# A change to a kernel

A Trainium2 kernel in Tile for eight cores. Each change is traced through the code before it is run; then its result is given, and at the end why.

## The inputs

From the reference program:

~~~python
kernel_name = 'mk_recurrent_d1_jaxref_r8_ce0326'
~~~

The reference program's inputs, by name, type and shape, before any split over the cores:

~~~text
L0_attn_x: bfloat16 [16, 256, 128]
L0_attn_x_r: bfloat16 [1, 1, 128]
L0_attn_x_w: bfloat16 [1, 1, 128]
L0_attn_x_k: bfloat16 [1, 1, 128]
L0_attn_x_v: bfloat16 [1, 1, 128]
L0_attn_x_a: bfloat16 [1, 1, 128]
L0_attn_x_g: bfloat16 [1, 1, 128]
L0_attn_W_r: bfloat16 [128, 128]
L0_attn_W_w: bfloat16 [128, 128]
L0_attn_W_k: bfloat16 [128, 128]
L0_attn_W_v: bfloat16 [128, 128]
L0_attn_W_a: bfloat16 [128, 128]
L0_attn_W_g: bfloat16 [128, 128]
L0_attn_W_out: bfloat16 [128, 128]
L0_attn_b_out: bfloat16 [128]
L0_attn_gn_w: bfloat16 [128]
L0_attn_gn_b: bfloat16 [128]
L0_ffn_Wg: bfloat16 [4, 128, 4]
L0_ffn_bg: bfloat16 [4, 4]
L0_ffn_W1: bfloat16 [4, 128, 512]
L0_ffn_b1: bfloat16 [4, 512]
L0_ffn_W2: bfloat16 [4, 512, 128]
L0_ffn_b2: bfloat16 [4, 128]
~~~

## The kernel

This version passes the check below.

~~~python
import ml_dtypes
import numpy as np
from concourse import mybir
from concourse.libnrt import PhysicalAddress, get_dma_mask_from_physical, logical_to_physical_core_id
A = mybir.AluOpType
F = mybir.ActivationFunctionType
ET = mybir.EngineType
X = mybir.AxisListType.X
bf16 = mybir.dt.bfloat16
f32 = mybir.dt.float32
i32 = mybir.dt.int32
P = 128
T = 4
E = 4
C = 4
R = 4
PRE = "L0_attn_"
FFN = "L0_ffn_"
MIX = ["x_k", "x_w", "x_a", "x_v", "x_r", "x_g"]
WN = ["W_k", "W_w", "W_a", "W_v", "W_r", "W_g", "W_out"]
JK, JW, JA, JV, JR, JG = range(6)
N_WARM = 6
HEAD = [(0, 0, (0, 1)), (0, 0, (2, 3)), (0, 1, (0, 1)), (0, 1, (2, 3))] + [(1, None, (c,)) for c in range(4)]
ITEMS = [
    HEAD
    + [(2, None, (c,)) for c in range(4)]
    + [(3, 0, (0, 1)), (3, 0, (2, 3)), (3, 1, (0, 1)), (3, 1, (2, 3))]
] * 4
ITEMS[3] = ITEMS[3][:14] + [(3, 12, (0, 1, 2, 3)), (3, 13, (0, 1, 2, 3))]
def _tiles(hf):
    return range(T) if hf is None else (hf - 10,) if hf >= 10 else (2 * hf, 2 * hf + 1)
def input_shard_spec():
    return {"L0_attn_x": (("core_a", "core_b", "hbm"), None, None)}
def _bc(ap, dim, n):
    u = ap.unsqueeze(dim)
    shape = list(u.shape)
    shape[dim] = n
    return u.broadcast_to(shape)
def kernel(tc, ins, outs):
    nc = tc.nc
    ident_np = np.eye(P, dtype=np.float32)
    blk = np.kron(np.eye(16, dtype=np.float32), np.full((8, 8), 0.125, np.float32))
    cst_np = np.concatenate([ident_np, ident_np - blk, blk], axis=1).astype(ml_dtypes.bfloat16)
    cst_d = nc.inline_tensor(cst_np, name="cst_tab")
    sel_np = np.zeros((4, 2, 2, 256), np.float32)
    for c in range(C):
        sel_np[c, c // 2, c % 2, :] = 1.0
    sel_d = nc.inline_tensor(sel_np.reshape(4, 1024).astype(ml_dtypes.bfloat16), name="sel_tab")
    sl3_np = np.kron(np.eye(4, dtype=np.float32), np.ones((1, P), np.float32))
    sl3_d = nc.inline_tensor(sl3_np.astype(ml_dtypes.bfloat16), name="sl3_tab")
    exp_np = np.zeros((P, T, P), np.float32)
    for t in range(T):
        for d in range(P):
            exp_np[16 * t + d // 8, t, d] = 1.0
    exp_d = nc.inline_tensor(exp_np.reshape(P, T * P).astype(ml_dtypes.bfloat16), name="exp_tab")
    with (
        tc.sbuf_pool(name="const", bufs=1) as cp,
        tc.sbuf_pool(name="work", bufs=1) as wp,
        tc.sbuf_pool(name="hm", bufs=5) as hp,
        tc.sbuf_pool(name="rt", bufs=2) as rp,
        tc.psum_pool(name="ph", bufs=4) as ph,
        tc.psum_pool(name="py", bufs=2) as py,
        tc.psum_pool(name="pc", bufs=1) as pc,
    ):
        with tc.manual_schedule(engines={ET.PE, ET.Activation, ET.DVE, ET.SP, ET.Pool}):
            res = _body(tc, ins, cst_d, exp_d, sel_d, sl3_d, cp, wp, hp, rp, ph, py, pc)
            _gather(tc, outs[0], res, wp)
def _body(tc, ins, cst_d, exp_d, sel_d, sl3_d, cp, wp, hp, rp, ph, py, pc):
    nc = tc.nc
    v, g, s, pe = nc.vector, nc.gpsimd, nc.scalar, nc.tensor
    x_t = cp.tile([P, T, P], bf16, name="x_t")
    cst = cp.tile([P, 3 * P], bf16, name="cst")
    ident, img, blk8 = cst[:, 0:P], cst[:, P : 2 * P], cst[:, 2 * P : 3 * P]
    w1 = cp.tile([P, E, 512], bf16, name="w1")
    w2 = cp.tile([P, E, C, P], bf16, name="w2")
    vecb = cp.tile([P, P], bf16, name="vecb")
    vecm = cp.tile([P, P], bf16, name="vecm")
    bgp = cp.tile([P, R * E], bf16, name="bgp")
    b2x = cp.tile([P, T, P], bf16, name="b2x")
    b2y = cp.tile([P, T, P], bf16, name="b2y")
    cwa = cp.tile([P, P], bf16, name="cwa")
    ctk = cp.tile([P, T, P], f32, name="ctk")
    bop = cp.tile([P, P], bf16, name="bop")
    wg = cp.tile([P, R, E], bf16, name="wg")
    ones = cp.tile([P, P], bf16, name="ones")
    wz = cp.tile([P, 512], bf16, name="wz")
    sel = cp.tile([P, 2, 512], bf16, name="sel")
    sel3 = cp.tile([P, 512], bf16, name="sel3")
    wt = [cp.tile([P, 1, P], bf16, name=f"wt{j}") for j in range(7)]
    W1, W2 = ins[FFN + "W1"], ins[FFN + "W2"]
    nc.sync.dma_start(out=x_t[:], in_=ins["L0_attn_x"][:, :, :].flatten().rearrange("(p t d) -> p t d", p=P, t=T))
    s.dma_start(out=cst[:], in_=cst_d[:, :])
    v.memset(wz[:], 0.0)
    g.memset(sel3[:], 0.0)
    v.memset(vecb[:], 0.0)
    v.memset(sel[:], 0.0)
    v.memset(b2x[:], 0.0)
    v.memset(bop[:], 0.0)
    v.memset(vecm[:], 0.0)
    s.dma_start(out=vecb[0:16, :], in_=ins[FFN + "b1"][:, :].rearrange("e (c f) -> (e c) f", c=C))
    nc.sync.dma_start(out=sel[0:4, :, :], in_=sel_d[:, :].rearrange("k (j n) -> k j n", j=2))
    nc.sync.dma_start(out=w1[:, 0, :], in_=W1[0, :, :])
    nc.sync.dma_start(out=w2[:, 0, :, :], in_=W2[0, :, :].rearrange("(c f) h -> f c h", c=C))
    nc.sync.dma_start(out=w1[:, 1:4, :], in_=W1[1:4, :, :].rearrange("e h f -> h e f"))
    for e in range(1, E):
        nc.sync.dma_start(out=w2[:, e, :, :], in_=W2[e, :, :].rearrange("(c f) h -> f c h", c=C))
    for j, n in enumerate(MIX[4:] + ["gn_w", "gn_b"]):
        src = ins[PRE + n]
        nc.sync.dma_start(out=vecm[4 + j : 5 + j, :], in_=src[0, :, :] if j < 2 else src[:].unsqueeze(0))
    for j, n in enumerate(WN[0:3]):
        nc.sync.dma_start_transpose(out=wt[j][:], in_=ins[PRE + n][:, :])
    for t in range(T):
        nc.sync.dma_start(out=b2x[4 * t : 4 * t + 4, t, :], in_=ins[FFN + "b2"][:, :])
    for j, n in enumerate(WN[3:]):
        nc.sync.dma_start_transpose(out=wt[3 + j][:], in_=ins[PRE + n][:, :])
    expm = cp.tile([P, T, P], bf16, name="expm")
    nc.sync.dma_start(out=expm[:], in_=exp_d[:, :].rearrange("p (t d) -> p t d", t=T))
    nc.sync.dma_start(out=sel3[12:16, :], in_=sl3_d[:, :])
    nc.sync.dma_start(out=bop[0:1, :], in_=ins[PRE + "b_out"][:].unsqueeze(0))
    g.memset(bgp[:], 0.0)
    g.dma_start(out=wg[:], in_=ins[FFN + "Wg"][:, :, :].rearrange("r h e -> h r e"))
    g.dma_start(out=bgp[0:1, :], in_=ins[FFN + "bg"][:, :].flatten().unsqueeze(0))
    for j, n in enumerate(MIX[:4]):
        g.dma_start(out=vecm[j : j + 1, :], in_=ins[PRE + n][0, :, :])
    eps = cp.tile([P, 1], f32, name="eps")
    v.memset(eps[:], 1e-5)
    v.memset(ones[:], 0.0)
    v.memset(ones[0:1, :], 1.0)
    thr = cp.tile([P, E, E], f32, name="thr")
    v.memset(thr[:], 1e-37)
    for e in range(E):
        if e:
            v.memset(thr[:, e, 0:e], 0.0)
        v.memset(thr[:, e, e : e + 1], 3e38)
    cw_pad = [cp.tile([P, P], bf16, name=f"cwp{i}") for i in range(2)]
    for t_ in cw_pad:
        g.memset(t_[:], 0.0)
    g.memset(cwa[:], 0.0)
    g.memset(b2y[:], 0.0)
    for r in range(R):
        for t in range(T):
            q = 16 * r + 4 * t
            nc.sync.dma_start(out=b2y[q : q + 4, t, :], in_=ins[FFN + "b2"][:, :])
    for i in range(N_WARM):
        hw = ph.tile([P, 512], f32, name="h")
        pe.matmul(hw[:], lhsT=wz[:, 0:P], rhs=wz[:], start=True, stop=True)
    st = wp.tile([P, T, 6], f32, name="st")
    mv = wp.tile([P, T, 2], f32, name="mv")
    sd = wp.tile([P, T], f32, name="sd")
    rs = wp.tile([P, T], f32, name="rs")
    xn = wp.tile([P, T, P], bf16, name="xn")
    curb = pc.tile([P, T, P], f32, name="cur")
    cur = [curb[:, 0:2, :], curb[:, 2:4, :]]
    xseq = wp.tile([P, 2, 257], bf16, name="xseq")
    g.memset(xseq[:, :, 0:1], 0.0)
    def stats(hf):
        for t in (2 * hf, 2 * hf + 1):
            v.bn_stats(out=st[:, t, :], in_=x_t[:, t, :])
        for t in (2 * hf, 2 * hf + 1):
            v.bn_aggr(out=mv[:, t, :], in_=st[:, t, :])
        k = slice(2 * hf, 2 * hf + 2)
        s.activation(out=sd[:, k], in_=mv[:, k, 1], func=F.Sqrt, bias=eps[:])
    def recip(hf):
        k = slice(2 * hf, 2 * hf + 2)
        v.reciprocal(out=rs[:, k], in_=sd[:, k])
    def norm1(t):
        v.tensor_scalar(
            out=xn[:, t, :], in0=x_t[:, t, :], scalar1=mv[:, t, 0:1], scalar2=rs[:, t : t + 1],
            op0=A.subtract, op1=A.mult,
        )
    def normT(t):
        pe.matmul(curb[:, t, :], lhsT=xn[:, t, :], rhs=ident, start=(t == 0), stop=False, skip_group_check=True)
    curTs = {}
    def cast(r, hf):
        if hf == 0:
            curTs[r] = hp.tile([P, T, P], bf16, name="curT", bufs=2)
        v.tensor_copy(curTs[r][:, 2 * hf : 2 * hf + 2, :], cur[hf])
    b1t = cp.tile([P, 16], f32, name="b1t")
    hts, hms, ys = {}, {}, {}
    biased = set()
    def ht():
        return ph.tile([P, 512], f32, name="h")
    def bias1(r, k):
        h = hts[r, k] = ht()
        biased.add((r, k))
        pe.matmul(h[:], lhsT=vecb[:], rhs=sel[:, k % 2, :] if k < 8 else sel3[:], start=True, stop=False, skip_group_check=True)
    def seed(r, k):
        e, hf, cs = ITEMS[r][k]
        h = hts[r, k] = ht()
        biased.add((r, k))
        b = e * C + cs[0]
        n = len(cs)
        v.tensor_copy(h[:].rearrange("f (c n) -> f c n", c=n), _bc(b1t[:, b : b + n], 2, 512 // n))
    def mm1(r, k):
        e, hf, cs = ITEMS[r][k]
        pre_b = (r, k) in biased
        apart = k == 0 and not pre_b
        if not pre_b:
            hts[r, k] = [ht(), ht()] if apart else ht()
        curT = curTs[r]
        for i, c in enumerate(cs):
            h = hts[r, k][i] if apart else hts[r, k]
            if hf is None:
                o, rhs = h[:], curT[:].rearrange("h t p -> h (t p)")
            else:
                tl = _tiles(hf)
                w = P * len(tl)
                o = h[:, 0:w] if apart else h[:, w * i : w * i + w]
                rhs = curT[:, tl[0] : tl[-1] + 1, :].rearrange("h t p -> h (t p)")
            pe.matmul(
                o, lhsT=w1[:, e, c * P : (c + 1) * P], rhs=rhs, start=not pre_b, stop=True, skip_group_check=pre_b
            )
    def act(r, k):
        e, hf, cs = ITEMS[r][k]
        h = hts.pop((r, k))
        hm = hms[r, k] = hp.tile([P, 512], bf16, name="hm")
        if (r, k) in biased:
            s.activation(out=hm[:], in_=h[:], func=F.Gelu_apprx_tanh)
            return
        w = 512 // len(cs)
        for i, c in enumerate(cs):
            s.activation(
                out=hm[:, w * i : w * i + w], in_=h[i][:, 0:w] if isinstance(h, list) else h[:, w * i : w * i + w], func=F.Gelu_apprx_tanh,
                bias=b1t[:, e * C + c : e * C + c + 1],
            )
    def mm2(r, k):
        e, hf, cs = ITEMS[r][k]
        hm = hms.pop((r, k))
        key = (r, e, hf if e == 3 else None)
        fresh = key not in ys
        if fresh:
            ys[key] = pc.tile([P, T, P], f32, name="yt", tag="cur") if hf == 12 else ph.tile([P, T, P], f32, name="h") if hf == 13 else py.tile([P, T, P], f32, name="y")
        y = ys[key]
        tiles = _tiles(hf)
        for i, c in enumerate(cs):
            for j, t in enumerate(tiles):
                col = (len(tiles) * P * i if hf is not None else 0) + j * P
                pe.matmul(
                    y[:, t, :], lhsT=hm[:, col : col + P], rhs=w2[:, e, c, :],
                    start=fresh, stop=(c == C - 1), skip_group_check=True,
                )
                fresh = False
    lgs = {}
    def logits(r, hf):
        if hf == 0:
            lgs[r] = pc.tile([P, T, E], f32, name="lg", tag="m")
            pe.matmul(
                lgs[r][:], lhsT=ones[:], rhs=_bc(bgp[:, r * E : (r + 1) * E], 1, T),
                start=True, stop=False, skip_group_check=True,
            )
        for t in (2 * hf, 2 * hf + 1):
            pe.matmul(
                lgs[r][:, t, :], lhsT=curTs[r][:, t, :], rhs=wg[:, r, :], start=False, stop=(t == T - 1),
                skip_group_check=True,
            )
    rt = {}
    def router1(r):
        l = rp.tile([P, T, E], f32, name="l")
        v.tensor_copy(l[:], lgs.pop(r)[:])
        d = rp.tile([P, T, E, E], f32, name="d")
        v.tensor_tensor(out=d[:], in0=_bc(l[:], 2, E), in1=_bc(l[:], 3, E), op=A.subtract)
        gt = rp.tile([P, T, E * E], f32, name="gt")
        v.tensor_tensor(
            out=gt[:], in0=d[:].rearrange("p t e f -> p t (e f)"),
            in1=_bc(thr[:].rearrange("p e f -> p (e f)"), 1, T), op=A.is_ge,
        )
        rk = rp.tile([P, T, E], f32, name="rk")
        v.tensor_reduce(out=rk[:], in_=gt[:].rearrange("p t (e f) -> p t e f", e=E), axis=X, op=A.add)
        m2 = rp.tile([P, T, E], f32, name="m2")
        v.tensor_scalar(out=m2[:], in0=rk[:], scalar1=1.5, scalar2=0.5, op0=A.is_lt, op1=A.mult)
        ml = rp.tile([P, T, E], f32, name="ml")
        v.tensor_tensor(out=ml[:], in0=m2[:], in1=l[:], op=A.mult)
        sm = rp.tile([P, T], f32, name="sm")
        v.tensor_reduce(out=sm[:], in_=ml[:], axis=X, op=A.add)
        df = rp.tile([P, T, E], f32, name="df")
        v.tensor_tensor(out=df[:], in0=l[:], in1=_bc(sm[:], 2, E), op=A.subtract)
        rt[r] = (df, m2)
    cws = {}
    def router2(r):
        df, m2 = rt.pop(r)
        th = rp.tile([P, T, E], f32, name="th")
        s.activation(out=th[:], in_=df[:], func=F.Tanh)
        cw = cws[r] = rp.tile([P, T, E], f32, name="cw")
        v.scalar_tensor_tensor(out=cw[:], in0=th[:], scalar=1.0, in1=m2[:], op0=A.add, op1=A.mult)
        c16 = cw[:].rearrange("p t e -> p (t e)")
        if r < R - 1:
            v.tensor_copy(cw_pad[r % 2][:, 0 : T * E], c16)
            g.tensor_copy(cwa[:, 16 * r : 16 * r + 16], c16)
        else:
            v.tensor_copy(cwa[:, 16 * r : 16 * r + 16], c16)
    def zmul(r, e, hf=None):
        y = ys.pop((r, e, hf))
        k = slice(0, T) if hf is None else slice(2 * hf, 2 * hf + 2)
        z = rp.tile([P, T, P], bf16, name="z", bufs=4)
        v.tensor_tensor(out=z[:, k, :], in0=y[:, k, :], in1=_bc(cws[r][:, k, e], 2, P), op=A.mult)
        return z
    def add(a, b):
        o = rp.tile([P, T, P], bf16, name="a2", bufs=3)
        v.tensor_tensor(out=o[:], in0=a[:], in1=b[:], op=A.add)
        return o
    def tr_acc(hf, z):
        for t in (2 * hf, 2 * hf + 1):
            pe.matmul(
                curb[:, t, :], lhsT=z[:, t, :], rhs=ident, start=False, stop=False, skip_group_check=True
            )
    cwt = {}
    def cwT(r):
        p = pc.tile([P, P], f32, name="cwtp", tag="m" if r < R - 1 else "cur")
        pe.matmul(p[:], lhsT=(cw_pad[r % 2] if r < R - 1 else cwa)[:], rhs=ident, start=True, stop=True)
        o = cwt[r] = rp.tile([P, P], bf16, name="cwt")
        M["cwtp"] = p
        if r < R - 1:
            v.tensor_copy(o[:], p[:])
    def cwt3():
        v.tensor_copy(cwt[R - 1][:], M["cwtp"][:])
    def b2acc(r, hf):
        for t in (2 * hf, 2 * hf + 1):
            pe.matmul(
                curb[:, t, :], lhsT=b2x[:, t, :], rhs=cwt[r][:], start=False, stop=False, skip_group_check=True
            )
    M = {}
    def xcopy(hf):
        for t in (2 * hf, 2 * hf + 1):
            g.tensor_copy(xseq[:, :, 1 + t : 257 : 4], curTs[0][:, t, :].rearrange("h (s p) -> h s p", s=2))
    xms = {}
    def xdiff():
        xx = M["xx"] = wp.tile([P, 512], bf16, name="xx")
        g.tensor_tensor(
            out=xx[:].rearrange("d (s n) -> d s n", s=2), in0=xseq[:, :, 0:256], in1=xseq[:, :, 1:257], op=A.subtract
        )
    def xmix(a, b):
        for j in range(a, b):
            xm0 = wp.tile([P, 512], bf16, name="xmt", bufs=6)
            v.tensor_scalar(out=xm0[:], in0=M["xx"][:], scalar1=M["vt"][:, j : j + 1], scalar2=None, op0=A.mult)
            xm = xms[j] = wp.tile([P, 512], bf16, name=f"xm{j}")
            g.tensor_tensor(
                out=xm[:].rearrange("d (s n) -> d s n", s=2), in0=xm0[:].rearrange("d (s n) -> d s n", s=2),
                in1=xseq[:, :, 1:257], op=A.add,
            )
    def vecs():
        vtm = pc.tile([P, P], bf16, name="vtm", tag="m")
        pe.transpose(vtm[:], vecm[:], ident)
        vt = M["vt"] = cp.tile([P, 8], f32, name="vt")
        v.tensor_copy(vt[:, 0:6], vtm[:, 0:6])
        v.tensor_scalar(out=vt[:, 6:8], in0=vtm[:, 6:8], scalar1=0.25, scalar2=None, op0=A.mult)
        xmix(0, 3)
    bo2 = wp.tile([P, P], bf16, name="bo2")
    def proj(j, pt):
        pe.matmul(pt[:], lhsT=wt[j][:, 0, :], rhs=xms[j][:], start=True, stop=True)
        return pt
    def ptanh(name, pt, scale, dt_):
        o = M[name] = wp.tile([P, 512], dt_, name=name)
        s.activation(out=o[:], in_=pt[:], func=F.Tanh, scale=scale)
    def vproj():
        pt = proj(JV, pc.tile([P, 512], f32, name="vpj", tag="m"))
        uv = M["uv"] = wp.tile([P, 512], f32, name="uv")
        v.scalar_tensor_tensor(out=uv[:], in0=pt[:], scalar=0.25, in1=M["kk"][:], op0=A.mult, op1=A.mult)
    def ucalc():
        u = M["u"] = wp.tile([P, 512], f32, name="u")
        v.scalar_tensor_tensor(out=u[:], in0=M["ta"][:], scalar=1.0, in1=M["uv"][:], op0=A.add, op1=A.mult)
    def decay():
        dec = M["dec"] = wp.tile([P, 2, 256], f32, name="dec")
        v.tensor_scalar(
            out=dec[:].rearrange("d s n -> d (s n)"), in0=M["tw"][:], scalar1=-0.5, scalar2=0.5, op0=A.mult, op1=A.add
        )
        v.memset(dec[:, :, 0:1], 0.0)
    def scan():
        sc = M["sc"] = wp.tile([P, 512], f32, name="sc")
        v.tensor_tensor_scan(
            out=sc[:], data0=M["dec"][:].rearrange("d s n -> d (s n)"), data1=M["u"][:], initial=0.0,
            op0=A.mult, op1=A.add,
        )
    def mcalc():
        m = M["m"] = wp.tile([P, 512], bf16, name="m")
        v.scalar_tensor_tensor(out=m[:], in0=M["tr"][:], scalar=1.0, in1=M["sc"][:], op0=A.add, op1=A.mult)
    def mcenter():
        mcp = pc.tile([P, 512], f32, name="mcp", tag="m")
        pe.matmul(mcp[:], lhsT=img, rhs=M["m"][:], start=True, stop=True)
        mc = M["mc"] = wp.tile([P, 512], bf16, name="mc")
        v.tensor_copy(mc[:], mcp[:])
        sq = M["sq"] = wp.tile([P, 512], bf16, name="sq")
        v.tensor_tensor(out=sq[:], in0=mc[:], in1=mc[:], op=A.mult)
    def var():
        vp = pc.tile([P, T, 16], f32, name="vp", tag="m")
        for t in range(T):
            pe.matmul(
                vp[:, t, :], lhsT=M["sq"][:, P * t : P * t + P], rhs=blk8[:, 0:P:8], start=(t == 0), stop=(t == T - 1),
                skip_group_check=True,
            )
        ve = wp.tile([P, 64], f32, name="ve")
        v.tensor_scalar(
            out=ve[:], in0=vp[:].rearrange("p t g -> p (t g)"), scalar1=0.00064, scalar2=None, op0=A.add
        )
        hi = wp.tile([P, 64], i32, name="hi")
        v.tensor_scalar(out=hi[:], in0=ve[:].bitcast(i32), scalar1=1, scalar2=None, op0=A.logical_shift_right)
        y0 = wp.tile([P, 64], f32, name="y0")
        v.tensor_scalar(
            out=y0[:].bitcast(i32), in0=hi[:], scalar1=-1.0, scalar2=float(0x5F3759DF), op0=A.mult, op1=A.add
        )
        M["ve"], M["y0"] = ve, y0
        newton(0)
        newton(1)
    def newton(it):
        y0, ve = M["y0"], M["ve"]
        q1 = wp.tile([P, 64], f32, name="q1")
        g.tensor_tensor(out=q1[:], in0=y0[:], in1=y0[:], op=A.mult)
        q2 = wp.tile([P, 64], f32, name="q2")
        g.tensor_tensor(out=q2[:], in0=q1[:], in1=ve[:], op=A.mult)
        q3 = wp.tile([P, 64], f32, name="q3")
        g.tensor_scalar(out=q3[:], in0=q2[:], scalar1=-0.5, scalar2=1.5, op0=A.mult, op1=A.add)
        y1 = M["y0"] = wp.tile([P, 64], f32, name="y1")
        out = y1[:] if it == 0 else rpad[:, 0:64]
        g.tensor_tensor(out=out, in0=q3[:], in1=y0[:], op=A.mult)
    rpad = wp.tile([P, P], bf16, name="rpad")
    g.memset(rpad[:], 0.0)
    rtT = wp.tile([P, P], bf16, name="rtT")
    def rsT():
        rp_ = pc.tile([P, P], bf16, name="rsp", tag="m")
        pe.transpose(rp_[:], rpad[:], ident)
        v.tensor_copy(rtT[:], rp_[:])
    def rexp():
        re_ = M["re"] = pc.tile([P, T, P], f32, name="rexp", tag="m")
        for t in range(T):
            pe.matmul(
                re_[:, t, :], lhsT=expm[:, t, :], rhs=rtT[:], start=(t == 0), stop=(t == T - 1), skip_group_check=True
            )
    def gnorm():
        mn = wp.tile([P, 512], bf16, name="mn")
        v.tensor_tensor(out=mn[:], in0=M["re"][:].rearrange("d t p -> d (t p)"), in1=M["mc"][:], op=A.mult)
        mn2 = M["mn2"] = wp.tile([P, 512], bf16, name="mn2")
        g.tensor_scalar(
            out=mn2[:], in0=mn[:], scalar1=M["vt"][:, 6:7], scalar2=M["vt"][:, 7:8], op0=A.mult, op1=A.add
        )
    def gate():
        q = M["q"] = wp.tile([P, 512], bf16, name="q")
        g.tensor_tensor(out=q[:], in0=M["tgp"][:], in1=M["mn2"][:], op=A.mult)
    def gate1():
        tgp = M["tgp"] = wp.tile([P, 512], bf16, name="tgp")
        g.tensor_scalar(out=tgp[:], in0=M["tg"][:], scalar1=1.0, scalar2=None, op0=A.add)
    def wout():
        sp = pc.tile([P, T, P], f32, name="sp", tag="m")
        pe.matmul(sp[:], lhsT=ones[:], rhs=_bc(bo2[:], 1, T), start=True, stop=False, skip_group_check=True)
        for t in range(T):
            pe.matmul(
                sp[:, t, :], lhsT=M["q"][:, t:512:4], rhs=wt[6][:, 0, :], start=False, stop=(t == T - 1),
                skip_group_check=True,
            )
        M["s2"] = sp
    def misc0():
        v.tensor_scalar(out=bo2[:], in0=bop[:], scalar1=0.5, scalar2=None, op0=A.mult)
    hooks = {
        (0, 4): [vecs],
        (0, 7): [lambda: xmix(3, 6)],
        (1, 1): [misc0, decay],
        (1, 5): [vproj, ucalc],
        (1, 8): [scan],
        (2, 1): [mcenter],
        (2, 3): [var],
        (2, 11): [rsT],
        (3, 2): [rexp, gate1],
        (3, 5): [gnorm, cwt3],
        (3, 7): [gate],
    }
    boundary = {
        0: [(JK, "kk", 1.0, f32), (JW, "tw", 0.5, f32), (JA, "ta", 0.5, f32)],
        1: [(JR, "tr", 0.5, bf16)],
        2: [(JG, "tg", 0.5, bf16)],
    }
    cwt_at = {0: 7, 1: 7, 2: 8, 3: 4}
    stats(0)
    stats(1)
    vtb = pc.tile([P, P], bf16, name="vtb", tag="m")
    pe.transpose(vtb[:], vecb[:], ident)
    bias1(0, 0)
    bias1(0, 1)
    recip(0)
    norm1(0)
    norm1(1)
    normT(0)
    normT(1)
    v.tensor_copy(b1t[:], vtb[:, 0:16])
    recip(1)
    norm1(2)
    cast(0, 0)
    norm1(3)
    mm1(0, 0)
    normT(2)
    normT(3)
    cast(0, 1)
    mm1(0, 1)
    bias1(0, 2)
    bias1(0, 3)
    mm1(0, 2)
    mm1(0, 3)
    logits(0, 0)
    logits(0, 1)
    xcopy(0)
    xcopy(1)
    xdiff()
    router1(0)
    fin = wp.tile([P, T, P], bf16, name="fin")
    pre1 = wp.tile([P, T, P], f32, name="pre1")
    pre2 = wp.tile([P, T, P], f32, name="pre2")
    res = wp.tile([P, T, P], bf16, name="res")
    thf = wp.tile([P, T, P], bf16, name="thf")
    vv = wp.tile([P, T, P], bf16, name="vv")
    tv = wp.tile([P, T, P], bf16, name="tv")
    def finish1(hf):
        y = ys.pop((R - 1, 3, hf))
        for t in _tiles(hf):
            v.scalar_tensor_tensor(
                out=fin[:, t, :], in0=y[:, t, :], scalar=cws[R - 1][:, t, 3:4], in1=pre2[:, t, :], op0=A.mult, op1=A.add
            )
    def fvv(hf, s2):
        k = slice(2 * hf, 2 * hf + 2)
        v.tensor_tensor(out=vv[:, k, :], in0=fin[:, k, :], in1=s2, op=A.mult)
    def ftanh(q):
        s.activation(out=thf[:, q, :], in_=fin[:, q, :], func=F.Tanh, scale=0.5)
    def fres1(hf):
        k = slice(2 * hf, 2 * hf + 2)
        v.scalar_tensor_tensor(
            out=tv[:, k, :], in0=thf[:, k, :], scalar=1.0, in1=vv[:, k, :], op0=A.add, op1=A.mult
        )
    def fres2(hf):
        k = slice(2 * hf, 2 * hf + 2)
        v.tensor_tensor(out=res[:, k, :], in0=tv[:, k, :], in1=x_t[:, k, :], op=A.add)
    def fp_b2():
        fp = M["fp"] = pc.tile([P, T, P], f32, name="finp", tag="cur")
        for t in range(T):
            pe.matmul(
                fp[:, t, :], lhsT=cwt[R - 1][:], rhs=b2y[:, t, :], start=(t == 0), stop=(t == T - 1), skip_group_check=True
            )
    for r in range(R):
        last = r == R - 1
        nb = boundary.get(r, ())
        pts = []
        def more_proj(n):
            while len(pts) < min(n, len(nb)):
                pts.append(proj(nb[len(pts)][0], ht()))
        for k in range(16):
            act(r, k)
            if k == (6 if r == 0 else 4):
                router2(r)
            mm2(r, k)
            if k + 4 < 16:
                if not last or k + 4 < 14:
                    mm1(r, k + 4)
            if last and k == 11:
                bias1(r, 15)
            if last and k in (11, 12):
                mm1(r, k + 3)
            if last and k == 13:
                wout()
            if k == (6 if r == 0 else 5):
                z0 = zmul(r, 0)
                if last:
                    z0c = wp.tile([P, T, P], f32, name="z0c")
                    g.tensor_tensor(out=z0c[:], in0=ctk[:], in1=z0[:], op=A.add)
            if k == cwt_at[r]:
                cwT(r)
            if k == 7 and not last:
                z1 = zmul(r, 1)
                acc = rp.tile([P, T, P], bf16, name="a1", bufs=2)
                (g if r == 1 else v).tensor_tensor(out=acc[:], in0=z0[:], in1=z1[:], op=A.add)
            if last and k == 6:
                fp_b2()
            if last and k == 7:
                v.tensor_tensor(out=pre1[:], in0=M["fp"][:], in1=z0c[:], op=A.add)
                y1 = ys.pop((r, 1, None))
                zz = wp.tile([P, T, P], f32, name="zz")
            if last and k == 10:
                seed(r, k + 4)
            if last and k in (7, 10):
                for t in (0, 1) if k == 7 else (2, 3):
                    v.scalar_tensor_tensor(
                        out=zz[:, t, :], in0=y1[:, t, :], scalar=cws[r][:, t, 1:2], in1=pre1[:, t, :],
                        op0=A.mult, op1=A.add,
                    )
            if last and k == 11:
                y = ys.pop((r, 2, None))
                for t in range(T):
                    v.scalar_tensor_tensor(
                        out=pre2[:, t, :], in0=y[:, t, :], scalar=cws[r][:, t, 2:3], in1=zz[:, t, :],
                        op0=A.mult, op1=A.add,
                    )
            if k == 11 and not last:
                y2 = ys.pop((r, 2, None))
                z2 = rp.tile([P, T, P], bf16, name="z", bufs=4)
                a2 = rp.tile([P, T, P], bf16, name="a2", bufs=2)
                def z2mul(k):
                    v.tensor_tensor(
                        out=z2[:, k, :], in0=y2[:, k, :], in1=_bc(cws[r][:, k, 2], 2, P), op=A.mult
                    )
                def a2add(k):
                    v.tensor_tensor(out=a2[:, k, :], in0=acc[:, k, :], in1=z2[:, k, :], op=A.add)
                z2mul(slice(0, 2))
                a2add(slice(0, 2))
            if not last:
                if k == 13:
                    b2acc(r, 0)
                    b2acc(r, 1)
                    more_proj(2)
                    z3a = zmul(r, 3, 0)
                    z2mul(slice(2, 4))
                    tr_acc(0, a2)
                    tr_acc(0, z3a)
                    cast(r + 1, 0)
                    a2add(slice(2, 4))
                if k == 15:
                    more_proj(3)
                    for pt, (j, name, sc_, dt_) in zip(pts, nb):
                        ptanh(name, pt, sc_, dt_)
                    z3b = zmul(r, 3, 1)
                    mm1(r + 1, 0)
                    tr_acc(1, a2)
                    tr_acc(1, z3b)
                    cast(r + 1, 1)
                    mm1(r + 1, 1)
                    logits(r + 1, 0)
                    bias1(r + 1, 2)
                    mm1(r + 1, 2)
                    logits(r + 1, 1)
                    if r == 0:
                        bias1(r + 1, 3)
                    mm1(r + 1, 3)
                    g.tensor_tensor(out=ctk[:], in0=(xn if r == 0 else ctk)[:], in1=a2[:], op=A.add)
                    for hf, z3 in ((0, z3a), (1, z3b)):
                        q = slice(2 * hf, 2 * hf + 2)
                        g.tensor_tensor(out=ctk[:, q, :], in0=ctk[:, q, :], in1=z3[:, q, :], op=A.add)
                    if r == 1:
                        mcalc()
                    router1(r + 1)
            else:
                if k == 13:
                    finish1(0)
                if k == 15:
                    s2b = wp.tile([P, 2, P], bf16, name="s2b")
                    ftanh(slice(0, 2))
                    fvv(0, M["s2"][:, 0:2, :])
                    finish1(12)
                    s.copy(out=s2b[:], in_=M["s2"][:, 2:4, :])
                    ftanh(slice(2, 3))
                    fres1(0)
                    fres2(0)
                    finish1(13)
                    ftanh(slice(3, 4))
                    fvv(1, s2b[:])
                    fres1(1)
                    fres2(1)
            for f in hooks.get((r, k), ()):
                f()
    return res
def _gather(tc, out, res, wp):
    nc = tc.nc
    every = wp.tile([P, 8, T, P], bf16, name="every")
    ov = out[:, :, :].flatten().rearrange("(r p t d) -> p r t d", r=8, p=P, t=T)
    near, far = slice(1, 4), slice(4, 8)
    with tc.collective(replica_groups=[list(range(8))], shared_outs=[every[:]], sems=4) as cc:
        for arm in tc.SwitchCoreId([ET.Pool, ET.SP]):
            rank = arm.logical % 8
            base = arm.logical - rank
            phys = [logical_to_physical_core_id(base + r, arm.node_id_4) for r in range(8)]
            masks = [get_dma_mask_from_physical(phys[r], phys[0]) for r in range(8)]
            if rank == 0:
                cc.wait_entry_barrier(synchronizes=[every[:]])
            for hf in range(2):
                k = slice(2 * hf, 2 * hf + 2)
                if rank == 0:
                    nc.sync.dma_start(out=ov[:, 0, k, :], in_=res[:, k, :])
                    for gi, grp in enumerate((near, far)):
                        n = sum(bin(m).count("1") for m in masks[grp])
                        cc.wait_inc(cc.sems[2 * hf + gi], n, acquire=[every[:, grp, k, :]])
                        nc.sync.dma_start(out=ov[:, grp, k, :], in_=every[:, grp, k, :])
                else:
                    pa = PhysicalAddress.from_phys(phys[0], node_id=arm.node_id_4)
                    cc.remote_dma(
                        every[:, rank, k, :], res[:, k, :], remote_sem=cc.sems[2 * hf + (rank >= 4)], pid=pa.pnc,
                        routing_id=pa.rid, dma_engine_mask=masks[rank],
                    )
~~~

## The check

Each version is built for the chip and then run in the instruction-level simulator with its race detector on. The run must end, and the outputs must be finite and agree with the reference within bounds. A version can fail by a data race, a semaphore race, a deadlock, NaN or inf, wrong values, a read of memory that it has not written, or a refusal by the build. The simulator fills memory that was never written with NaN and refuses most reads of bytes that still belong to an earlier tile. Tile gives a tile its slot at its first write; tiles of one tag take their slots in the order in which the code first writes them, while other ready work may be reordered; a deadlock over slots is found when the kernel is built. The race detector takes semaphore waits and drains, with what follows from them, as order. Queue order serves between TensorE's matmuls and transposes, except in the row-tile case below; on another engine it does not order a compute instruction's write after an earlier compute instruction's read, whatever the distance. It also counts as data races, when nothing orders them, two engines on one PSUM bank and 32-partition quadrant, reads included; two matmuls from different row tiles of one tiling mode into one bank and quadrant; and two Pool instructions in which different Q7 cores both read or both write the same 16 partitions, the cores being counted from each operand's start partition. A wait on an engine's compute instruction covers its earlier compute instructions. Most reads of SBUF or PSUM bytes last written under another tensor's name are refused, padding included.

## Change 1, to the kernel above

~~~diff
--- before.py
+++ after.py
@@ -77,9 +77,6 @@
     vecm = cp.tile([P, P], bf16, name="vecm")
     bgp = cp.tile([P, R * E], bf16, name="bgp")
     b2x = cp.tile([P, T, P], bf16, name="b2x")
-    b2y = cp.tile([P, T, P], bf16, name="b2y")
-    cwa = cp.tile([P, P], bf16, name="cwa")
-    ctk = cp.tile([P, T, P], f32, name="ctk")
     bop = cp.tile([P, P], bf16, name="bop")
     wg = cp.tile([P, R, E], bf16, name="wg")
     ones = cp.tile([P, P], bf16, name="ones")
@@ -135,12 +132,6 @@
     cw_pad = [cp.tile([P, P], bf16, name=f"cwp{i}") for i in range(2)]
     for t_ in cw_pad:
         g.memset(t_[:], 0.0)
-    g.memset(cwa[:], 0.0)
-    g.memset(b2y[:], 0.0)
-    for r in range(R):
-        for t in range(T):
-            q = 16 * r + 4 * t
-            nc.sync.dma_start(out=b2y[q : q + 4, t, :], in_=ins[FFN + "b2"][:, :])
     for i in range(N_WARM):
         hw = ph.tile([P, 512], f32, name="h")
         pe.matmul(hw[:], lhsT=wz[:, 0:P], rhs=wz[:], start=True, stop=True)
@@ -229,7 +220,7 @@
         key = (r, e, hf if e == 3 else None)
         fresh = key not in ys
         if fresh:
-            ys[key] = pc.tile([P, T, P], f32, name="yt", tag="cur") if hf == 12 else ph.tile([P, T, P], f32, name="h") if hf == 13 else py.tile([P, T, P], f32, name="y")
+            ys[key] = pc.tile([P, T, P], f32, name="yt", tag="cur") if key == (R - 1, 3, 0) else ph.tile([P, T, P], f32, name="h") if hf == 13 else py.tile([P, T, P], f32, name="y")
         y = ys[key]
         tiles = _tiles(hf)
         for i, c in enumerate(cs):
@@ -283,11 +274,7 @@
         cw = cws[r] = rp.tile([P, T, E], f32, name="cw")
         v.scalar_tensor_tensor(out=cw[:], in0=th[:], scalar=1.0, in1=m2[:], op0=A.add, op1=A.mult)
         c16 = cw[:].rearrange("p t e -> p (t e)")
-        if r < R - 1:
-            v.tensor_copy(cw_pad[r % 2][:, 0 : T * E], c16)
-            g.tensor_copy(cwa[:, 16 * r : 16 * r + 16], c16)
-        else:
-            v.tensor_copy(cwa[:, 16 * r : 16 * r + 16], c16)
+        v.tensor_copy(cw_pad[r % 2][:, 0 : T * E], c16)
     def zmul(r, e, hf=None):
         y = ys.pop((r, e, hf))
         k = slice(0, T) if hf is None else slice(2 * hf, 2 * hf + 2)
@@ -306,13 +293,38 @@
     cwt = {}
     def cwT(r):
         p = pc.tile([P, P], f32, name="cwtp", tag="m" if r < R - 1 else "cur")
-        pe.matmul(p[:], lhsT=(cw_pad[r % 2] if r < R - 1 else cwa)[:], rhs=ident, start=True, stop=True)
+        pe.matmul(p[:], lhsT=cw_pad[r % 2][:], rhs=ident, start=True, stop=True)
         o = cwt[r] = rp.tile([P, P], bf16, name="cwt")
         M["cwtp"] = p
         if r < R - 1:
             v.tensor_copy(o[:], p[:])
     def cwt3():
         v.tensor_copy(cwt[R - 1][:], M["cwtp"][:])
+    cwb = {}
+    def cwB(r):
+        p = pc.tile([P, T, P], f32, name="cwbp", tag="m")
+        for t in range(T):
+            col = cw_pad[r % 2][:, 4 * t + 3 : 4 * t + 4].broadcast_to([P, P])
+            pe.matmul(p[:, t, :], lhsT=col, rhs=ident, start=(t == 0), stop=(t == T - 1), skip_group_check=True)
+        o = cwb[r] = rp.tile([P, T, P], bf16, name="cwb")
+        v.tensor_copy(o[:], p[:])
+    def scale3(r, k):
+        e, hf, cs = ITEMS[r][k]
+        hm = hms.pop((r, k))
+        o = hms[r, k] = rp.tile([P, 512], bf16, name="hs", bufs=3)
+        w = cwb[r][:, 2 * hf : 2 * hf + 2, :].rearrange("f t p -> f (t p)")
+        v.tensor_tensor(
+            out=o[:].rearrange("f (c n) -> f c n", c=2), in0=hm[:].rearrange("f (c n) -> f c n", c=2),
+            in1=_bc(w, 1, 2), op=A.mult,
+        )
+    def mm2cur(r, k):
+        e, hf, cs = ITEMS[r][k]
+        hm = hms.pop((r, k))
+        for i, c in enumerate(cs):
+            pe.matmul(
+                cur[hf], lhsT=w2[:, e, c, :], rhs=hm[:, 256 * i : 256 * i + 256], start=False, stop=False,
+                skip_group_check=True,
+            )
     def b2acc(r, hf):
         for t in (2 * hf, 2 * hf + 1):
             pe.matmul(
@@ -528,7 +540,10 @@
         fp = M["fp"] = pc.tile([P, T, P], f32, name="finp", tag="cur")
         for t in range(T):
             pe.matmul(
-                fp[:, t, :], lhsT=cwt[R - 1][:], rhs=b2y[:, t, :], start=(t == 0), stop=(t == T - 1), skip_group_check=True
+                fp[:, t, :], lhsT=curTs[R - 1][:, t, :], rhs=ident, start=(t == 0), stop=False, skip_group_check=True
+            )
+            pe.matmul(
+                fp[:, t, :], lhsT=cwt[R - 1][:], rhs=b2x[:, t, :], start=False, stop=(t == T - 1), skip_group_check=True
             )
     for r in range(R):
         last = r == R - 1
@@ -541,7 +556,8 @@
             act(r, k)
             if k == (6 if r == 0 else 4):
                 router2(r)
-            mm2(r, k)
+            if last or k < 12:
+                mm2(r, k)
             if k + 4 < 16:
                 if not last or k + 4 < 14:
                     mm1(r, k + 4)
@@ -553,11 +569,10 @@
                 wout()
             if k == (6 if r == 0 else 5):
                 z0 = zmul(r, 0)
-                if last:
-                    z0c = wp.tile([P, T, P], f32, name="z0c")
-                    g.tensor_tensor(out=z0c[:], in0=ctk[:], in1=z0[:], op=A.add)
             if k == cwt_at[r]:
                 cwT(r)
+            if k == cwt_at[r] + 1 and not last:
+                cwB(r)
             if k == 7 and not last:
                 z1 = zmul(r, 1)
                 acc = rp.tile([P, T, P], bf16, name="a1", bufs=2)
@@ -565,7 +580,7 @@
             if last and k == 6:
                 fp_b2()
             if last and k == 7:
-                v.tensor_tensor(out=pre1[:], in0=M["fp"][:], in1=z0c[:], op=A.add)
+                v.tensor_tensor(out=pre1[:], in0=M["fp"][:], in1=z0[:], op=A.add)
                 y1 = ys.pop((r, 1, None))
                 zz = wp.tile([P, T, P], f32, name="zz")
             if last and k == 10:
@@ -596,24 +611,30 @@
                 z2mul(slice(0, 2))
                 a2add(slice(0, 2))
             if not last:
-                if k == 13:
+                if k == 12:
                     b2acc(r, 0)
                     b2acc(r, 1)
+                    tr_acc(0, a2)
                     more_proj(2)
-                    z3a = zmul(r, 3, 0)
+                    scale3(r, 12)
+                    mm2cur(r, 12)
                     z2mul(slice(2, 4))
-                    tr_acc(0, a2)
-                    tr_acc(0, z3a)
+                if k == 13:
+                    scale3(r, 13)
+                    mm2cur(r, 13)
+                    a2add(slice(2, 4))
                     cast(r + 1, 0)
-                    a2add(slice(2, 4))
+                if k == 14:
+                    scale3(r, 14)
                 if k == 15:
                     more_proj(3)
                     for pt, (j, name, sc_, dt_) in zip(pts, nb):
                         ptanh(name, pt, sc_, dt_)
-                    z3b = zmul(r, 3, 1)
+                    scale3(r, 15)
                     mm1(r + 1, 0)
                     tr_acc(1, a2)
-                    tr_acc(1, z3b)
+                    mm2cur(r, 14)
+                    mm2cur(r, 15)
                     cast(r + 1, 1)
                     mm1(r + 1, 1)
                     logits(r + 1, 0)
@@ -623,10 +644,6 @@
                     if r == 0:
                         bias1(r + 1, 3)
                     mm1(r + 1, 3)
-                    g.tensor_tensor(out=ctk[:], in0=(xn if r == 0 else ctk)[:], in1=a2[:], op=A.add)
-                    for hf, z3 in ((0, z3a), (1, z3b)):
-                        q = slice(2 * hf, 2 * hf + 2)
-                        g.tensor_tensor(out=ctk[:, q, :], in0=ctk[:, q, :], in1=z3[:, q, :], op=A.add)
                     if r == 1:
                         mcalc()
                     router1(r + 1)
~~~

### Trace

1. Hunks in the diff's order.
 - The tiles `b2y`, `cwa` and `ctk` go, with their memsets and 16 b2 DMAs.
 - `mm2` gives tag `cur` to key (3,3,0) instead of `hf == 12`.
 - `router2` always writes `cw_pad[r % 2]`.
 - `cwT` always reads `cw_pad[r % 2]`.
 - New are `cwB` (PSUM tag `m`, SBUF `cwb`), `scale3` (SBUF `hs`, bufs 3) and `mm2cur` (accumulates into `curb`).
 - `fp_b2` adds an identity matmul of `curTs[3]` and uses `b2x`.
 - `mm2` is skipped for k≥12 in rounds 0 to 2, and `z0c` goes.
 - The blocks at k=12 to 15 are reordered, with `more_proj(2)` now at k=12, and the `ctk` updates go.

2. Removed names. `b2y` was read only in `fp_b2`, `cwa` only in `router2` and `cwT`, and `ctk` only in `z0c` and the updates. Each reader is replaced. `z3a` and `z3b` fed only `tr_acc` and `ctk`, both gone. Space: 1024+256+2048 plus `z0c` 2048 = 5376 bytes leave; `cwb` 2×1024 and `hs` 3×1024 = 5120 enter. SBUF does not grow.

3. Does `cwB` compute the right broadcast? `cw_pad[r % 2][:, 4 * t + 3 : 4 * t + 4].broadcast_to([P, P])` is [token, 128] with every column equal to cw[token, t, 3], since `c16` is "(t e)". With `rhs=ident`, out[m, n] = cw[n, t, 3] on every partition m. For t=0 the column is 3, for t=3 it is 15, both inside the 16 written columns. A zero step in the stationary operand lies within the range the Trainium skill (TensorE page) gives for fast weight load. Start only at t=0 clears the bank; t=1..3 overwrite cleared bits. The values are right.

4. Tag `m` has one slot. Round 0 writes `vtb`, `lg`, `vtm` (k=4), `cwtp` (k=7), `cwbp` (k=8). Round 1 has `vpj` (k=5), `cwtp` (7), `cwbp` (8). Round 2 has `mcp` (1), `vp` (3), `cwtp` (8), `cwbp` (9), `rsp` (11). Each is read by DVE in the code before the next first write: `v.tensor_copy(o[:], p[:])` closes `cwbp`. In round 3, `rexp` (k=2) is read by `gnorm` (k=5), and `cwT(3)` uses `cur`, so nothing wedges between. No slot cycle here.

5. Layout of `scale3` and `mm2cur`. Items 12 to 15 of rounds 0 to 2 have hf 0,0,1,1 and two values of c. `hm` holds 256 columns per c, ordered (t p). `w` is `cwb` tiles 2hf and 2hf+1 flattened to 256, broadcast over c. All operands are bf16 in SBUF at partition 0, so no mixed quadrants. `mm2cur` has lhsT `w2[:, e, c, :]` [f, h] and rhs [f, 256], giving [h, token]. `normT` also leaves `curb` as [h, token]. The output view is [128, 2, 128] and the rhs [128, 256]: 256 free elements each, contiguous, in one order. Whether the builder wants equal rank is not shown by any printed line. Bits: `normT` started with t=0 and wrote t=1..3 before any `mm2cur`, so start=False accumulates.

6. Is each contribution counted once? Per round `curb` gets `b2acc`, `a2` = z0+z1+z2 by `tr_acc`, and expert 3 by four `mm2cur` calls: hf 0 from items 12 and 13, hf 1 from items 14 and 15. `cast(r+1, 0)` at k=13 follows `mm2cur(r, 13)` and the earlier `tr_acc(0, a2)`. `cast(r+1, 1)` follows items 14 and 15. `a2add(slice(2, 4))` at k=13 follows `z2mul(slice(2, 4))` at k=12 and precedes `tr_acc(1, a2)` at k=15. The sum is complete.

7. PSUM bank of `curb`: DVE reads half 0 in `cast` while later TensorE writes reach half 1. Could they meet? The next TensorE write is `tr_acc(1, a2)` at k=15, and Tile serializes different engines on one bank of a tensor, waits being inserted. That dependency orders the pair.

8. Tag `h` has four slots. In round 0 at k=12 after `act(0, 12)`, items 13, 14, 15 hold three. pt0 takes the fourth, and pt1 needs a fifth. Does this deadlock? pt1's first write waits for item 13's release, after `act(0, 13)`, coded later on ScalarE. That instruction needs `mm1(0, 13)`, issued at k=9 and ahead of pt1 on TensorE, and an `hm` slot: five slots, with items 8 to 11 consumed by `mm2` before pt1. ScalarE has only `act(0, 12)` in front. No edge returns to pt1, so TensorE merely stalls. pt2 at k=15 takes a slot freed by item 14; the three `ptanh` calls then precede `mm1(1, 0)`. Rounds 1 and 2 have one projection each, so pt0 takes the free slot.

9. `hs` slots: items 12, 13, 14 take three. Item 15 waits for `mm2cur(r, 12)`, which stands before it and needs only `scale3(r, 12)`. `hm` of 12 is freed by `scale3`. No loop.

10. Round 3, tag `cur`: `curb` (last read `cast(3, 1)`), `cwtp` (k=4, read by `cwt3` at k=5), `finp` (k=6, read at k=7), then `yt` at `mm2(3, 12)`. `finish1(0)` pops key (3,3,0) at k=13. Item 14 now takes a `py` slot: e=1's last read is `zz` at k=10, and e=2 is read at k=11, both before k=14. `finish1(12)` pops its key at k=15. The swap is consistent.

11. `fp_b2`: `curTs[3]` [h, token] against ident gives [token, h], the state after three rounds. The second matmul uses `cwt[3]`, whose row 4t+e is cw of round 3, against `b2x` rows 4t..4t+3; other `b2x` rows are zero by memset. `cw_pad[1]` was rewritten at k=4 before `cwT(3)`. start is True only at t=0. Then `pre1` = fp + z0 with one PSUM input. `z0` lives until k=7, with no later `z` tile in round 3. The state is now rounded to bf16 once at cast, and `fin` is bf16 anyway, so the added error is small.

12. Weighing: no certain fault was found. The riskiest new access is pt1's fifth `h` tile at k=12, closed by `act(0, 13)` depending only on `mm1(0, 13)` and earlier work. Remaining doubt lies in the mixed-rank matmul operands of `mm2cur` and in the added bf16 rounding. The forecast is a pass.

Verdict before the run: it passes the check (chance of passing: 83 in 100).

### Result

The version passed the check.

## Why change 1 passed

A near version deadlocked:

~~~text
concourse.bass_interp.DeadlockException: Deadlock detected!
Tile yt_302 (needed by I-303, InstMatmult from kernel.py::229) is waiting for a slot of tag 'cur' of pool 'pc' (bufs=1); all of that tag's slots are held by cur_215.
If the tiles on a line above must be live at the same time, raise bufs= for their tag or give some of them another tag.
Core 0, ins I-304, InstMatmult from kernel.py::229 deadlocked waiting for instruction I-303, InstMatmult from kernel.py::229 to start in instruction I-304
Core 0, ins I-305, InstMatmult from kernel.py::229 deadlocked waiting for instruction I-303, InstMatmult from kernel.py::229 to start in instruction I-305
[cut]
~~~

From that version to this one:

~~~diff
--- before.py
+++ after.py
@@ -221,5 +221,5 @@
         fresh = key not in ys
         if fresh:
-            ys[key] = pc.tile([P, T, P], f32, name="yt", tag="cur") if hf == 0 else ph.tile([P, T, P], f32, name="h") if hf == 13 else py.tile([P, T, P], f32, name="y")
+            ys[key] = pc.tile([P, T, P], f32, name="yt", tag="cur") if key == (R - 1, 3, 0) else ph.tile([P, T, P], f32, name="h") if hf == 13 else py.tile([P, T, P], f32, name="y")
         y = ys[key]
         tiles = _tiles(hf)
~~~

The easiest place to break is the choice of slot in `mm2`. Tag `cur` of pool `pc` (bufs=1) holds `curb`, which the running state needs until `cast(3, 1)` at the end of round 2. Any `yt` first written earlier waits for a release that comes only after matmuls queued behind it on TensorE.

The near version's test was `hf == 0`. `HEAD` starts with `(0, 0, (0, 1))`, so `mm2(0, 0)` in round 0 is fresh with hf 0 and asks for `cur`. The message fits: `yt_302`, needed by I-303, waits for the slot held by `cur_215`, and I-304 and I-305 wait behind I-303. The message gives no item, but line 229 is the matmul of `mm2`, and tiles of one tag are first written in code order, so the tile next after `curb` in `cur` is that of `mm2(0, 0)`.

The passing test, `key == (R - 1, 3, 0)`, names one tile. It is first written at `mm2(3, 12)`, when `curb`, `cwtp` (read by `cwt3` at k=5) and `finp` (read for `pre1` at k=7) have had their last reads. The deciding rule, from the check's text and the message, is that a tile takes its slot at its first write and a tag with one slot serves one tile at a time.

On a chip. No chip run of this version is shown, and a pass in the simulator leaves that open.

The trace in hindsight. The forecast was right. Step 10 decided it: it walked `curb`, `cwtp`, `finp` and `yt` through the single `cur` slot in round 3. It did not say that `HEAD` also holds hf 0 items, so why hf alone cannot choose the slot stayed unstated.

Step 9 is false: `mm2cur(r, 12)` "needs only `scale3(r, 12)`". In round 0 it stands on TensorE behind the second projection of `more_proj(2)`, which by step 8 waits for `act(0, 13)`. That wait closes, so the conclusion holds. Step 2 counts `router2` among the readers of `cwa`, which it only wrote, and the list in step 4 leaves out the `lg` tiles written at k=15 of rounds 0 to 2 and `sp` at k=13 of round 3; neither changes a conclusion.

The pass settles, for the simulator, the doubts on mixed-rank operands in `mm2cur`, on the bf16 rounding within the bounds, and on the fifth `h` tile.

To carry over. When a condition that sends a tile to a one-slot tag is rewritten, run it over every item of every round, not just the intended one, and check that the slot's present holder has had its last read by each first write that matches.
